# A change to a kernel

A Trainium2 kernel in Tile. Each change is traced through the code before it is run; then its result is given, and at the end why.

## The inputs

From the reference program:

~~~python
kernel_name = 'mk_conv_preact_d2_conv_nchw256_f8a961'
def setup_inputs(seed: int = 0):
    np.random.seed(seed)
    _w = jnp.asarray
    def _rec_inputs():
        import jax
        import jax.numpy as jnp
        _gk = jax.random.key(seed)
        x = -0.0002928 + 1 * jax.random.normal(jax.random.fold_in(_gk, 1), (4, 256, 64, 64), jnp.float32)
        return x
    x = _rec_inputs()
    def _L0_conv_setup():
        import jax, jax.numpy as jnp
        import numpy as np
        from jax import lax
        NUM_HEADS = 8
        HEAD_DIM = 32
        DIM = NUM_HEADS * HEAD_DIM
        SR = 2
        B, H, W = (4, 64, 64)
        key = jax.random.key(seed)
        ks = jax.random.split(key, 6)
        x = jax.random.normal(ks[0], (B, DIM, H, W), dtype=jnp.float32)
        Wq = jax.random.normal(ks[1], (DIM, DIM), dtype=jnp.float32) * (1.0 / np.sqrt(DIM))
        Wk = jax.random.normal(ks[2], (DIM, DIM, SR, SR), dtype=jnp.float32) * (1.0 / np.sqrt(DIM * SR * SR))
        Wv = jax.random.normal(ks[3], (DIM, DIM, SR, SR), dtype=jnp.float32) * (1.0 / np.sqrt(DIM * SR * SR))
        rel_h = jax.random.normal(ks[4], (1, NUM_HEADS, HEAD_DIM, 1, H // SR), dtype=jnp.float32)
        rel_w = jax.random.normal(ks[5], (1, NUM_HEADS, HEAD_DIM, W // SR, 1), dtype=jnp.float32)
        return {'x': x, 'Wq': Wq, 'Wk': Wk, 'Wv': Wv, 'rel_h': rel_h, 'rel_w': rel_w}
    _L0_conv_all = _L0_conv_setup()
    _L0_conv_in = {k: v for k, v in _L0_conv_all.items() if k in ('Wq', 'Wk', 'Wv', 'rel_h', 'rel_w', )}
    del _L0_conv_all
    def _L1_conv_setup():
        import jax, jax.numpy as jnp
        import numpy as np
        from jax import lax
        DIM = 256
        NUM_HEADS = 8
        AREA = 4
        HEAD_DIM = DIM // NUM_HEADS
        def _conv1x1(x, w, b):
            return jnp.einsum('bchw,oc->bohw', x, w) + b[None, :, None, None]
        def _dwconv7(x, w, b):
            y = lax.conv_general_dilated(x, w, window_strides=(1, 1), padding=[(3, 3), (3, 3)], dimension_numbers=('NCHW', 'OIHW', 'NCHW'), feature_group_count=x.shape[1])
            return y + b[None, :, None, None]
        key = jax.random.key(seed)
        ks = jax.random.split(key, 7)
        B, C, H, W = (4, DIM, 64, 64)
        x = jax.random.normal(ks[0], (B, C, H, W), dtype=jnp.float32)
        s = 0.02
        w_qkv = jax.random.normal(ks[1], (3 * C, C), dtype=jnp.float32) * s
        b_qkv = jnp.zeros((3 * C,), dtype=jnp.float32)
        w_pe = jax.random.normal(ks[2], (C, 1, 7, 7), dtype=jnp.float32) * s
        b_pe = jnp.zeros((C,), dtype=jnp.float32)
        w_proj = jax.random.normal(ks[3], (C, C), dtype=jnp.float32) * s
        b_proj = jnp.zeros((C,), dtype=jnp.float32)
        return {'x': x, 'w_qkv': w_qkv, 'b_qkv': b_qkv, 'w_pe': w_pe, 'b_pe': b_pe, 'w_proj': w_proj, 'b_proj': b_proj}
    _L1_conv_all = _L1_conv_setup()
    _L1_conv_in = {k: v for k, v in _L1_conv_all.items() if k in ('w_qkv', 'b_qkv', 'w_pe', 'b_pe', 'w_proj', 'b_proj', )}
    del _L1_conv_all
    return {
        "x": x,
        "L0_conv_Wq": _L0_conv_in["Wq"],
        "L0_conv_Wk": _L0_conv_in["Wk"],
        "L0_conv_Wv": _L0_conv_in["Wv"],
        "L0_conv_rel_h": _L0_conv_in["rel_h"],
        "L0_conv_rel_w": _L0_conv_in["rel_w"],
        "L1_conv_w_qkv": _L1_conv_in["w_qkv"],
        "L1_conv_b_qkv": _L1_conv_in["b_qkv"],
        "L1_conv_w_pe": _L1_conv_in["w_pe"],
        "L1_conv_b_pe": _L1_conv_in["b_pe"],
        "L1_conv_w_proj": _L1_conv_in["w_proj"],
        "L1_conv_b_proj": _L1_conv_in["b_proj"],
    }
~~~

## The kernel

This version passes the check below. Parts that the changes do not touch are left out, as marked.

~~~python
from collections import deque
from contextlib import ExitStack
import concourse.bass as bass
import concourse.tile as tile
from concourse import mybir
from concourse.masks import make_identity
from concourse._compat import with_exitstack
FP = mybir.dt.float32
I32 = mybir.dt.int32
AF = mybir.ActivationFunctionType
ALU = mybir.AluOpType
AX = mybir.AxisListType
P = 128
B, C, HH, WW = 4, 256, 64, 64
N = HH * WW
CT = C // P
NH, HD = 8, 32
NAREA = 4
TA = N // NAREA
RA = HH // NAREA
MK = 1024
NKT = MK // P
CH = 512
NCH = N // CH
RC = CH // WW
HALO = 3
RH = HH // 2
PW = WW + 2 * HALO
RP = RA + 2 * HALO
XP = WW + 8
TY, TX, NY, XT, NP, TC = 16, 2, 4, WW // 2 + 4, 88, 8
BY, BX = 2 * 16 + 5, 2 + 7
NTAP = 49
EPS = 1e-5
SCALE = HD ** -0.5
MAX_STEPS = [[0, 1], [2, 3], [4], [5], [6], [7], [], []]
LIMIT = 1e25
PB = 6
BLOCKS = [("A", b) for b in range(B)] + [("B", b) for b in range(B)]
UNITS = 2 * NCH
PHASES = -(-2 * len(BLOCKS) * UNITS * NKT // 3)
# ... lines 42 to 59 left out
):
    nc = tc.nc
    V, S, G, T = nc.vector, nc.scalar, nc.gpsimd, nc.tensor
    const = ctx.enter_context(tc.tile_pool(name="const", bufs=1))
    pool = ctx.enter_context(tc.tile_pool(name="work", bufs=1))
    psum = ctx.enter_context(tc.tile_pool(name="psum", bufs=1, space=bass.MemoryType.PSUM))
    dram = ctx.enter_context(tc.tile_pool(name="dram", bufs=1, space=bass.MemoryType.DRAM))
    xv = x.rearrange("b (t p) n -> b p t n", p=P)
    ov = out.rearrange("b (t p) n -> b p t n", p=P)
    xmid = [[dram.tile([P, CT, CH], FP, name=f"xmid_{b}_{c}") for c in range(NCH)] for b in range(B)]
    vala = [[dram.tile([4, HD, NH, 4 * TX, XT], FP, name=f"vala_{b}_{a}") for a in range(NAREA)] for b in range(B)]
    vals = [dram.tile([HH + 2 * HALO, TX, C, XT], FP, name=f"vals_{b}") for b in range(B)]
    conv = [dram.tile([C, HD, NY, WW // TX], FP, name=f"conv_{b}") for b in range(B)]
    bands = dram.tile([C // TC, BY, BX, TC], FP, name="bands")
    mats = [dram.tile([NP, 2, TY, TX * TC], FP, name=f"mats_{k}") for k in range(C // TC)]
    def chunk_tile(name):
        return pool.tile([P, CT, CH], FP, tag="chunk", name=name, bufs=6)
    def load_chunk(b, c, name):
        xc = chunk_tile(f"{name}_{b}_{c}")
        nc.sync.dma_start(xc, xv[b][:, :, c * CH : (c + 1) * CH])
        return xc
    first = [pool.tile([P, CT, CH], FP, tag="p", name=f"first_{c}", bufs=PB) for c in range(PB)]
    rest_of_first = pool.tile([P, 4, CH], FP, tag="acc", name="first", bufs=2)
# ... lines 83 to 85 left out
    wq0_sb = const.tile([P, CT, C], FP, name="wq0_sb")
    wkv = const.tile([P, 2, CT, 4, C], FP, tag="wkv", name="wkv")
    wk0_sb, wv0_sb = wkv[:, 0], wkv[:, 1]
    wqkv_sb = const.tile([P, CT, 3, C], FP, name="wqkv_sb")
    wp_sb = const.tile([P, CT, C], FP, name="wp_sb")
# ... lines 91 to 93 left out
    relh_sb = const.tile([P, CT, 32], FP, name="relh_sb")
    relw_sb = const.tile([P, CT, 32], FP, name="relw_sb")
# ... lines 96 to 99 left out
    bqkv_sb = const.tile([P, 3, CT], FP, name="bqkv_sb")
    nc.sync.dma_start(bqkv_sb, bqkv.rearrange("k (t p) -> p k t", p=P))
    bpe_sb = const.tile([P, CT], FP, name="bpe_sb")
    nc.sync.dma_start(bpe_sb, bpe.rearrange("(t p) -> p t", p=P))
    bproj_sb = const.tile([P, CT], FP, name="bproj_sb")
    nc.sync.dma_start(bproj_sb, bproj.rearrange("(t p) -> p t", p=P))
    gmat = const.tile([P, P // 8, 8], FP, name="gmat")
# ... lines 107 to 116 left out
    neghalf = const.tile([P, CT], FP, name="neghalf")
    G.memset(neghalf, -0.5)
    ones = const.tile([P, HD], FP, name="ones")
    G.memset(ones, 1.0)
    eps = const.tile([P, 1], FP, name="eps")
    G.memset(eps, EPS)
    sums = const.tile([P, 2, len(BLOCKS) * UNITS], FP, name="sums")
    def product(out, lhsT, rhs, start, stop):
        for i in range(4):
            cols = slice(HD * i, HD * i + HD)
            T.matmul(out[cols, :], lhsT=lhsT[:, cols], rhs=rhs, start=start, stop=stop)
    def ps_banks(n, name):
        return psum.tile([P, 2, CH], FP, tag=f"s{n}", name=name, bufs=1)
    turn = [0]
    def ps_pair(name):
        turn[0] += 1
        return ps_banks(turn[0] % 3, name)
    def ps_side(name):
        if now[0] < 0:
            return ps_pair(name)[:, 0, :]
        return psum.tile([P, CH], FP, tag="side", name=name, bufs=1)
    plan = {}
    def at(g, j, f):
        g, j = g + int(j // NKT), int(j % NKT)
        plan.setdefault((g, j), []).append(f)
    side, quick = deque(), deque()
    now, last = [-1], len(BLOCKS) * UNITS * NKT
    def task(parts, f, *args):
        side.append([parts, f(*args), False])
    def soon_tasks(tasks):
        for n, (parts, f, *args) in enumerate(tasks):
            side.insert((1 if side and side[0][2] else 0) + n, [parts, f(*args), False])
    def advance():
        side[0][0] -= 1
        side[0][2] = True
        next(side[0][1], None)
        if side[0][0] == 0:
            side.popleft()
    def need(made, key):
        while key not in made:
            advance()
        return made[key]
    def begun():
        return bool(side) and side[0][2]
    def soon(f):
        if now[0] < 0:
            f()
        else:
            quick.append(f)
    stats, norms = {}, {}
    def stats_of(key):
        if key not in stats:
            stats[key] = pool.tile([P, CT, NCH, 6], FP, tag="st", name=f"st_{key[0]}{key[1]}", bufs=2)
        return stats[key]
    def plan_norm(key, g, j):
        name = f"{key[0]}{key[1]}"
        made = {}
        def aggregate():
            for tag, cols in (("mv", 2), ("gmean", 1), ("dev", 1), ("gvar", 1)):
                shape = [P, CT, cols] if cols > 1 else [P, CT]
                made[tag] = pool.tile(shape, FP, tag=tag, name=f"{tag}_{name}", bufs=2)
            mv = made["mv"]
            for t in range(CT):
                V.bn_aggr(out=mv[:, t, :], in_=stats[key][:, t].rearrange("p c s -> p (c s)"))
        def means():
            mv, mean, dev = made["mv"], made["gmean"], made["dev"]
            ps = ps_side(f"gm_{name}")[:, :CT]
            T.matmul(ps, lhsT=gmat, rhs=mv[:, :, 0], start=True, stop=True)
            S.copy(mean, ps)
            V.tensor_sub(dev, mv[:, :, 0], mean)
            V.tensor_mul(dev, dev, dev)
            V.tensor_add(dev, dev, mv[:, :, 1])
        def variances():
            ps = ps_side(f"gv_{name}")[:, :CT]
            T.matmul(ps, lhsT=gmat, rhs=made["dev"], start=True, stop=True)
            S.activation(made["gvar"], ps, AF.Identity, bias=eps)
            norm = pool.tile([P, 2, CT], FP, tag="norm", name=f"norm_{name}", bufs=8)
            shift, rstd = norm[:, 0, :], norm[:, 1, :]
            G.tensor_tensor(rstd, made["gvar"], neghalf, ALU.pow)
            G.tensor_tensor(shift, made["gmean"], rstd, ALU.mult)
            G.tensor_scalar(shift, shift, -1.0, None, ALU.mult)
            norms[key] = shift, rstd
# ... lines 199 to 201 left out
    def normalize(key, dst, src, t, by_vector=False):
        while key not in norms:
            while begun():
                advance()
            quick.popleft()()
        shift, rstd = norms[key]
        if by_vector:
            V.tensor_scalar(dst, src, rstd[:, t : t + 1], shift[:, t : t + 1], ALU.mult, ALU.add)
            return
        S.activation(dst, src, AF.Identity, bias=shift[:, t : t + 1], scale=rstd[:, t : t + 1])
    qs, ks, vs, atts, dens, avs = {}, {}, {}, {}, {}, {}
    spare = []
    def k_tile(key):
        return pool.tile([P, 2, MK], FP, tag="k", name="k_" + "_".join(map(str, key)), bufs=2)
    def v_tile(key):
        return pool.tile([P, NKT, C], FP, tag="v", name="v_" + "_".join(map(str, key)), bufs=2)
    HC = CH // 2
    accs, made_p = {}, {}
    in_bank, bank_count = tc.alloc_semaphore("in_bank"), [0]
    def acc_of(g):
        if g not in accs:
            accs[g] = pool.tile([P, 4, CH], FP, tag="acc", name="acc", bufs=2)
        return accs[g]
    def pair_of(h):
        return slice(2 * (h % 2), 2 * (h % 2) + 2)
    def acc_half(g, u):
        return acc_of(g).rearrange("p (l b) (u n) -> p u b l n", l=2, u=2)[:, u]
    def parts_of(f):
        full, half = (3 * f + 1) // 2, (3 * f // 2 + 1, 0) if f % 2 == 0 else (3 * f // 2, 1)
        return (full if full < last else None), (half if half[0] < last else None)
    def score_product(out, s, h, cols):
        g, j = divmod(s, NKT)
        rows, unit = slice(HD * h, HD * h + HD), units[g]
        return T.matmul(
            out, lhsT=unit[2]()[rows, unit[0], j * P : (j + 1) * P], rhs=unit[1]()[rows, cols], start=True, stop=True
        )
    def scores(f):
# ... lines 239 to 241 left out
        def half_product(h):
            u = half[1]
            return score_product(
                c[:, h // 2, HC * (h % 2) : HC * (h % 2) + HC], half[0], h, slice(HC * u, HC * u + HC)
            )
# ... lines 247 to 259 left out
        def exp_full(n):
            g, j = divmod(full, NKT)
            if j == 0:
                p = acc_of(g)[:, pair_of(n), :]
            else:
                p = pool.tile([P, 2, CH], FP, tag="p", name="p", bufs=PB)
            made_p[full, n] = p
            S.activation(p, (a, b)[n], AF.Exp, scale=SCALE)
        def exp_half():
            if half is None:
                return
            (g, j), u = divmod(half[0], NKT), half[1]
            if j == 0:
                p = acc_half(g, u)
            else:
                p = pool.tile([P, 2, CH], FP, tag="p", name="p", bufs=PB).rearrange("p b (l n) -> p b l n", l=2)
            made_p[half[0], 2 + u] = p
            S.activation(p, c.rearrange("p b (l n) -> p b l n", l=2), AF.Exp, scale=SCALE)
# ... lines 278 to 291 left out
    def add_up(s, n):
        g = s // NKT
        p, acc = made_p[s, n], acc_of(g)
        to = acc[:, pair_of(n), :] if n < 2 else acc_half(g, n - 2)
        V.tensor_add(to, to, p)
    def divisors(g, *extra):
        dens[g] = ps_side("den") if g < len(units) - 1 else ps_pair("den")[:, 0, :]
        acc = accs.pop(g)
        sets = [lambda h: acc[:, 2 * (h % 2) + h // 2, :]] + [lambda h: made_p[s, h % 2][:, h // 2, :] for s in extra]
        for n, p in enumerate(sets):
            for h in range(4):
                T.matmul(
                    dens[g][HD * h : HD * h + HD, :], lhsT=ones, rhs=p(h),
                    start=(n == 0), stop=(n == len(sets) - 1),
                )
    def divide(g, unit):
        if g == len(units) - 1:
            rb = pool.tile([P, CH], FP, tag="p", name="rb", bufs=PB)
            V.reciprocal(rb, dens[g])
            V.tensor_mul(unit[4]()[:, unit[0], :], avs.pop(g), rb)
            spare.extend((dens.pop(g), rb))
            return
        den_sb = pool.tile([P, CH], FP, tag="cout", name="den_sb", bufs=2)
        few = pool.tile([P, 2, CH // HD], FP, tag="few", name="few", bufs=2)
        rows = dram.tile([4, CH], FP, tag="rows", name=f"rows_{g}", bufs=4)
        S.copy(den_sb, dens.pop(g))
        G.dma_start(rows, den_sb[0:P:HD, :])
        G.dma_start(few[:, 0, :], rows.rearrange("h (q n) -> (h q) n", n=CH // HD))
        made = {}
        def reciprocals():
            rb = made["rb"] = pool.tile([P, CH], FP, tag="rb", name="rb", bufs=1)
            recs = dram.tile([4, CH], FP, tag="recs", name=f"recs_{g}", bufs=4)
            V.reciprocal(few[:, 1, :], few[:, 0, :])
            V.tensor_reduce(sums[:, :, g], few, AX.X, ALU.add)
            G.dma_start(recs.rearrange("h (q n) -> (h q) n", n=CH // HD), few[:, 1, :])
            for h in range(4):
                G.dma_start(rb[HD * h : HD * h + HD, :], recs[h : h + 1, :].to_broadcast([HD, CH]))
        def multiply():
            V.tensor_mul(unit[4]()[:, unit[0], :], avs.pop(g), made["rb"])
        at(*((g + 2, 0) if g < len(units) - 2 else (g + 1, 6)), reciprocals)
        at(*((g + 3, 0) if g < len(units) - 3 else (g + 2, 6) if g < len(units) - 2 else (g + 2, 0)), multiply)
    def att_of(key):
        if key not in atts:
            atts[key] = pool.tile([P, CT, CH], FP, tag="att", name="att_" + "_".join(map(str, key)), bufs=1)
        return atts[key]
    def plan_a(b, u, prep):
# ... lines 338 to 341 left out
        def look(c):
            seen[c] = first[c] if b == 0 else load_chunk(b, c, "xs")
        def add_stats(c):
            for t in range(CT):
                V.bn_stats(out=stats_of(key)[:, t, c, :], in_=seen[c][:, t, :])
        taps = {}
        def load(a):
            areas[a] = [first[2 * a + half] if b == 0 else load_chunk(b, 2 * a + half, "xa") for half in range(2)]
        def make_taps(a, n):
            t, i, half = n // 4, n // 2 % 2, n % 2
            if n == 0:
                h = pool.tile([P, CT, TA], FP, tag="h", name=f"taps_{b}_{a}", bufs=3)
# ... lines 354 to 381 left out
        def make_v(a, m):
            if "v" not in taps:
                taps["v"] = v_tile(key)
            v, ps = taps["v"], ps_side(f"v0ps_{b}_{a}_{m}")[:, :C]
            for n in range(8):
                t, i, w = n // 4, n // 2 % 2, n % 2
                product(
                    ps, lhsT=taps[a][:, t, i, w, m * P : (m + 1) * P], rhs=wv0_sb[:, t, 2 * i + w, :],
                    start=(n == 0), stop=(n == 7),
                )
                if n % 2 and n < 7:
                    yield
            S.copy(v[:, 2 * a + m, :], ps)
            if a == NAREA - 1 and m == 1:
                vs[key] = v
# ... lines 397 to 400 left out
        for a in range(NAREA):
# ... lines 402 to 405 left out
            for n in range(2):
                at(0, int(NKT * (g + 0.6 * n)), lambda a=a, n=n: task(4, make_k, a, n))
                at(0, int(NKT * (g + 0.6 * n + 1.2)), lambda a=a, n=n: task(4, make_v, a, n))
        xcs, hqs, made_q = {}, {}, {}
        def fetch(c):
            hqs[c] = load_chunk(b, c, "hq")
        def norm_chunk(c, t):
            normalize(key, hqs[c][:, t, :], hqs[c][:, t, :], t)
        def make_q(c, qd):
            if qd == 0:
                made_q[c] = pool.tile([P, 2, CH], FP, tag="q", name=f"q0_{b}_{c}", bufs=2)
            hq, ps = hqs[c], ps_side(f"q0ps_{b}_{c}_{qd}")
            for t in range(CT):
                product(
                    ps, lhsT=wq0_sb[:, t, qd * P : (qd + 1) * P], rhs=hq[:, t, :], start=(t == 0), stop=(t == CT - 1)
                )
                if t == 0:
                    yield
            S.copy(made_q[c][:, qd, :], ps)
            if qd == 1:
                qs["A", b, c] = made_q.pop(c)
                hqs.pop(c)
        def load_residual(c):
            xcs[c] = load_chunk(b, c, "xc")
        def add_residual(c):
            V.tensor_add(xcs[c], xcs[c], atts["A", b, c])
        def store_chunk(c):
            xc = xcs.pop(c)
            for t in range(CT):
                V.bn_stats(out=stats_of(("B", b))[:, t, c, :], in_=xc[:, t, :])
            nc.sync.dma_start(xmid[b][c], xc)
        for c in range(NCH):
            g = u + 2 * c
            at(g - 3, 4, lambda c=c: fetch(c))
            for t in range(CT):
                at(g - 2, 1 + 2 * t, lambda c=c, t=t: norm_chunk(c, t))
            for qd in range(2):
                at(g - 2, 4, lambda c=c, qd=qd: task(2, make_q, c, qd))
            at(g + 3, 0, lambda c=c: load_residual(c))
            at(g + 4, 1, lambda c=c: add_residual(c))
            at(g + 4, 2, lambda c=c: store_chunk(c))
        return [
            (
                n % 2,
                lambda n=n: need(qs, ("A", b, n // 2))[:, n % 2, :],
                lambda: need(ks, key),
                lambda: need(vs, key),
                lambda n=n: att_of(("A", b, n // 2)),
            )
            for n in range(UNITS)
        ]
    def plan_b(b, u):
        key = ("B", b)
        hs = {}
        def load(a):
            hs[a] = pool.tile([P, CT, TA], FP, tag="h", name=f"h1_{b}_{a}", bufs=3)
            for half in range(2):
                nc.sync.dma_start(hs[a][:, :, half * CH : (half + 1) * CH], xmid[b][2 * a + half])
        def norm(a, t):
            normalize(key, hs[a][:, t, :], hs[a][:, t, :], t)
        kvs, vcs = {}, {}
        def make_k(a, qd, half):
            if qd == 0 and half == 0:
                kvs["k"] = k_tile(("B", b, a))
            k, ps = kvs["k"], ps_side(f"k1ps_{b}_{a}_{qd}_{half}")
            for t in range(CT):
                product(
                    ps, lhsT=wqkv_sb[:, t, 1, qd * P : (qd + 1) * P],
                    rhs=hs[a][:, t, half * CH : (half + 1) * CH], start=(t == 0), stop=(t == CT - 1),
# ... lines 475 to 483 left out
        def load_v(a, n):
            vcs[a, n] = pool.tile([P, 2, 4 * TX, XT], FP, tag="vc", name=f"vc_{b}_{a}_{n}", bufs=4)
            nc.sync.dma_start(vcs[a, n], vala[b][a][:, :, 2 * n : 2 * n + 2].rearrange("t c h f x -> (t c) h f x"))
        def make_v(a, n):
            if n == 0:
                kvs["v"] = v_tile(("B", b, a))
            v, vc = kvs["v"], vcs.pop((a, n))
            V.transpose(
                out=v[:, :, 2 * n * HD : 2 * (n + 1) * HD].rearrange("p j (h x) -> p h j x", h=2),
                in_=vc[:, :, :, 1 : 1 + WW // TX],
            )
            if n == 3:
                vs["B", b, a] = v
        def make_q(c, qd):
            if qd == 0:
                kvs["q"] = pool.tile([P, 2, CH], FP, tag="q", name=f"q1_{b}_{c}", bufs=2)
            q, ps = kvs["q"], ps_side(f"q1ps_{b}_{c}_{qd}")
            for t in range(CT):
                product(
                    ps, lhsT=wqkv_sb[:, t, 0, qd * P : (qd + 1) * P],
                    rhs=hs[c // 2][:, t, (c % 2) * CH : (c % 2 + 1) * CH],
                    start=(t == 0), stop=(t == CT - 1),
                )
                if t == 0:
                    yield
            S.activation(q[:, qd, :], ps, AF.Identity, bias=bqkv_sb[:, 0, qd : qd + 1])
            if qd == 1:
                qs["B", b, c] = q
        for a in range(NAREA):
            g = u + 4 * a
            at(g - 6, 3, lambda a=a: load(a))
            for t in range(CT):
                at(g - 5, 2 + 3 * t, lambda a=a, t=t: norm(a, t))
            for n in range(4):
                at(g - 4, 1 + 4 * n, lambda a=a, n=n: task(2, make_k, a, n // 2, n % 2))
            for n in range(4):
                at(g - 3, 1 + 2 * n, lambda a=a, n=n: load_v(a, n))
                at(g - 2, 1 + 2 * n, lambda a=a, n=n: make_v(a, n))
        for c in range(NCH):
            for qd in range(2):
                at(u + 2 * c - 2, 4, lambda c=c, qd=qd: task(2, make_q, c, qd))
        rest, made_x = {}, {}
        def load_residual(c):
            made_x[c] = chunk_tile(f"xm_{b}_{c}")
            nc.sync.dma_start(made_x[c], xmid[b][c])
        def load_rest(c, t):
            if t == 0:
                rest[c] = chunk_tile(f"cv_{b}_{c}")
            cv = rest[c]
            for y in range(c * RC, (c + 1) * RC):
                n, r = y // TY, TY - 1 - y % TY
                nc.sync.dma_start(
                    cv[:, t, :].rearrange("p (f r x) -> p r f x", f=TX, r=RC)[:, y - c * RC],
                    conv[b][t * P : (t + 1) * P, r * TX : (r + 1) * TX, n, :],
                )
        def by_column(a):
            return a.rearrange("p (f q) -> p q f", f=TX)
        def add_conv(c, ts=range(CT)):
            cv, att = rest[c], atts["B", b, c]
            for t in ts:
                V.scalar_tensor_tensor(
                    by_column(cv[:, t, :]), by_column(cv[:, t, :]), bpe_sb[:, t : t + 1],
                    att[:, t, :].rearrange("p (q f) -> p q f", f=TX), ALU.add, ALU.add,
                )
        def project(c, to):
            cv, ps = rest[c], ps_side(f"ops_{b}_{c}_{to}")
            for t in range(CT):
                product(
                    ps, lhsT=wp_sb[:, t, to * P : (to + 1) * P], rhs=cv[:, t, :], start=(t == 0), stop=(t == CT - 1)
                )
                if t == 0:
                    yield
# ... lines 556 to 561 left out
        def project_last(c):
# ... lines 563 to 574 left out
            within = pool.tile([P, 2 * len(units)], FP, tag="p", name="within", bufs=PB)
            V.tensor_scalar(within, sums.rearrange("p k g -> p (k g)"), LIMIT, None, ALU.is_le)
            least = pool.tile([P, 1], FP, tag="least", name="least", bufs=1)
# ... lines 578 to 586 left out
        for c in range(NCH):
# ... lines 588 to 598 left out
            at(g, j, lambda c=c: add_conv(c))
            at(g, j + 2, lambda c=c: soon_tasks([(2, project, c, to) for to in range(CT)]))
        return [
            (
# ... lines 603 to 610 left out
    def plan_zeros(g):
        def zeros():
            width = vals[0][0].rearrange("f c x -> (f c x)").shape[0] // P
            zero = pool.tile([P, max(3 * width, BY * BX * C // P)], FP, tag="rows", name="zero", bufs=2)
            V.memset(zero, 0.0)
            flat = bands.rearrange("k y x c -> (k y x c)").rearrange("(p n) -> p n", p=P)
            nc.sync.dma_start(flat, zero[:, : flat.shape[1]])
            for b in range(B):
                for lo, hi in ((0, HALO), (HALO + HH, HH + 2 * HALO)):
                    nc.sync.dma_start(
                        vals[b][lo:hi].rearrange("r f c x -> (r f c x)").rearrange("(p n) -> p n", p=P),
                        zero[:, : (hi - lo) * width],
                    )
        def taps():
            tap = pool.tile([NTAP, C], FP, tag="cout", name="tap", bufs=2)
            nc.sync.dma_start(tap, wpe.rearrange("c k -> k c"))
            for n in range(7):
                nc.sync.dma_start(
                    bands[:, TY - 1 : TY + 6, TX + 5 - n, :].rearrange("k y c -> y k c"),
                    tap[n : n + 43 : 7, :].rearrange("y (k c) -> y k c", c=TC),
                )
        made = {}
        def matrices(k, dcs):
            if k not in made:
                made[k] = pool.tile([NP, 2, TY, TX * TC], FP, tag="band", name=f"made_{k}", bufs=2)
            band = made[k]
            for dc in dcs:
                p = NP // 2 * (dc // 2 % 2) + dc % 2
                nc.sync.dma_start(
                    band[p : p + 2 * (TY + 6) - 1 : 2, dc // 4],
                    bass.AP(
                        tensor=bands.tensor, offset=bands.offset + (k * BY * BX + TX + 5 - dc) * TC,
                        ap=[[BX * TC, TY + 6], [BX * TC, TY], [1, TX * TC]],
                    ),
                )
            if TX + 5 in dcs:
                nc.sync.dma_start(mats[k], made.pop(k))
        at(g, 0, zeros)
        at(g, 4, taps)
        for k in range(C // TC):
            for n in range(TX + 6):
                at(g + 1, 8 * k + n, lambda k=k, n=n: matrices(k, [n]))
    stored = {}
    def plan_values(b, c, start):
        made = {}
        def load():
            made["h"] = chunk_tile(f"hv_{b}_{c}")
            nc.sync.dma_start(made["h"], xmid[b][c])
        def norm(t):
            normalize(("B", b), made["h"][:, t, :], made["h"][:, t, :], t)
        def values(t):
            vout = pool.tile([P, RC, TX, XT], FP, tag="vout", name=f"vout_{b}_{c}_{t}", bufs=2)
            V.memset(vout[:, :, :, 0], 0.0)
            V.memset(vout[:, :, :, 1 + WW // TX :], 0.0)
            h = made["h"]
            ps = ps_side(f"vals_ps_{b}_{c}_{t}")
            for tt in range(CT):
                product(
                    ps, lhsT=wqkv_sb[:, tt, 2, t * P : (t + 1) * P], rhs=h[:, tt, :],
                    start=(tt == 0), stop=(tt == CT - 1),
                )
                if tt == 0:
                    yield
            S.activation(
                vout[:, :, :, 1 : 1 + WW // TX], ps.rearrange("p (r x f) -> p r f x", r=RC, f=TX), AF.Identity,
                bias=bqkv_sb[:, 2, t : t + 1],
            )
            for n in range(2):
                nc.sync.dma_start(
                    vala[b][c // 2][2 * (c % 2) + n, :, 4 * t : 4 * t + 4].rearrange("c h f x -> h c (f x)"),
                    vout[:, 4 * n : 4 * n + 4].rearrange("p r f x -> p (r f x)"),
                )
            out = vout.rearrange("p r f x -> p r (f x)")
            for f in range(TX):
                at_row = (1 - f) * (XT - 1)
                nc.sync.dma_start(
                    vals[b][HALO + c * RC : HALO + (c + 1) * RC, f, t * P : (t + 1) * P, :].rearrange("r p x -> p r x"),
                    out[:, :, at_row : at_row + XT],
                )
            if t == CT - 1:
                stored[b, c] = True
        when = int(start * NKT)
        at(0, when - 3, load)
        for t in range(CT):
            at(0, when + 5 + t, lambda t=t: norm(t))
        for t in range(CT):
            at(0, when + 7, lambda t=t: task(2, values, t))
    loaded = {}
    shares = deque((b, k) for b in range(B) for k in range(C // TC))
    def load_share(must):
# ... lines 701 to 710 left out
        if b and (b * (C // TC) + k) % 3 == 2:
            place = const.tile([P, 2 * CT * 4 * C], FP, tag="wkv", name=f"share_{b}_{k}")
# ... lines 713 to 715 left out
        else:
            band = pool.tile([NP, 2, TY, TX * TC], FP, tag="band", name=f"band_{b}_{k}", bufs=2)
            xs = pool.tile([NP, 2, NY, TC, XT], FP, tag="rows", name=f"rows_{b}_{k}", bufs=2)
# ... lines 719 to 729 left out
    def convolve(b, n):
# ... lines 731 to 740 left out
                            ),
                            lhsT=band[:, half].rearrange("p y (x c) -> p (y x) c", c=TC)[:, :, 4 * i + m],
                            rhs=xs[:, half, :, 4 * i + m, : WW // TX], start=(half == 0), stop=(half == 1),
                        )
            if k == 0:
                load_share(False)
                yield
        out = pool.tile([P, 4, size], FP, tag="cout", name=f"cout_{b}_{n}", bufs=2)
        S.copy(out.rearrange("p i y -> p (i y)"), ps)
        nc.sync.dma_start(
            conv[b][16 * n : 16 * n + 16].rearrange("(i c) m y x -> (c m) i (y x)", i=4), out
        )
        load_share(False)
        yield
    def plan_conv(b, n, start):
        when = int(start * NKT)
        room = 3 if b else 2
        for _ in range(room if n == 0 else 0):
            at(0, when - 8, lambda: len(loaded) < room and load_share(True))
        at(0, when, lambda: task(2, convolve, b, n))
    units = []
    for i, (layer, b) in enumerate(BLOCKS):
        u = i * UNITS
        if layer == "A":
            units += plan_a(b, u, u - UNITS)
            plan_norm(("B", b), u + UNITS + 2, 3)
        else:
            units += plan_b(b, u)
    plan_zeros(2)
    for b in range(B):
        for c in range(NCH):
            plan_values(b, c, (18.4, 42, 54.5, 67)[b] + (2.0, 1.5, 1.3, 2.2)[b] * c)
        for n in range(C // 16):
            plan_conv(b, n, (36, 58, 75.5, 93.5)[b] + (1.36, 1.06, 1.1, 1.1)[b] * n)
    def do(g, j):
        for f in plan.pop((g, j), []):
            f()
    for g, j in sorted(k for k in plan if k[0] < 0):
        do(g, j)
        while side:
            advance()
    engines = mybir.EngineType
    ctx.enter_context(
        tc.manual_schedule(engines={engines.PE, engines.Activation, engines.DVE, engines.Pool, engines.SP})
    )
    final = len(units) - 1
    av_of, weights_left, sums_left, opened = {}, {}, {}, set()
    to_add, to_divide = deque(), deque()
    def accumulate(s, u):
        g = s // NKT
        if g not in weights_left:
            av_of[g] = psum.tile([P, CH], FP, tag="av", name="av", bufs=1)
            weights_left[g] = 2 * NKT
        weighted(s, av_of[g], u)
        weights_left[g] -= 2 if u is None else 1
        if weights_left[g] <= 2 * (NKT - 1):
            opened.add(g)
    def evict(g):
        if weights_left[g] == 0 and g in av_of:
            avs[g] = pool.tile([P, CH], FP, tag="av", name="av_sb", bufs=2)
            S.copy(avs[g], av_of.pop(g))
    def add_ready():
        for _ in range(len(to_add)):
            s, n = to_add.popleft()
            g = s // NKT
            if s % NKT and g not in opened:
                to_add.append((s, n))
                continue
            if s % NKT and s != last - 1:
                add_up(s, n)
            sums_left[g] = sums_left.get(g, 2 * NKT) - 1
            if sums_left[g] == 0:
                to_divide.append(g)
    def side_parts(budget):
        mine, done = side[0] if side else None, 0
        while done < budget and side and side[0] is mine:
            advance()
            done += 1
        return done
    def boundary(parts):
        return next((n for n in range(1, len(parts)) if parts[n][0] // NKT != parts[0][0] // NKT), 0)
    f = step = 0
    before = []
    while f < PHASES or before or plan or side or quick or to_add or to_divide:
        now[0] = step
        exps = scores(f) if f < PHASES else [lambda: None] * 3
        mine = []
        if f < PHASES:
            full, half = parts_of(f)
            mine = sorted(([half] if half else []) + [(full, None)], key=lambda b: b[0])
        due = bool(to_divide)
        exps[0]()
        add_ready()
        due = bool(to_divide) if f >= PHASES else due
        exps[1]()
        cut = boundary(before)
        for s, u in before[:cut]:
            accumulate(s, u)
        if cut:
            evict(before[0][0] // NKT)
        exps[2]()
        waiting = sum(n for n, *_ in side)
        if due and not begun():
            g = to_divide.popleft()
            divisors(g, *([last - 1] if g == final else []))
            if g < final:
                divide(g, units[g])
            waiting = 0
        elif cut or waiting > 4 or due or f >= PHASES:
            side_parts(2)
        elif boundary(mine):
            side_parts(1 if begun() else 2 if waiting >= 4 else 0)
        else:
            side_parts(1)
        for s, u in before[cut:]:
            accumulate(s, u)
        add_ready()
        if f >= PHASES:
            side_parts(2)
        if before:
            evict(before[-1][0] // NKT)
        if quick and not begun():
            quick.popleft()()
        while step < -(-3 * (f + 1) // 2):
            do(*divmod(step, NKT))
            step += 1
        before = mine
        to_add.extend((s, n) for s, u in mine for n in ((0, 1) if u is None else (2 + u,)))
        f += 1
class PairUnit:
    def __init__(self, group, qd, s):
        self.group, self.qd, self.s = group, qd, s
@with_exitstack
def general_path(
    ctx: ExitStack,
    tc: tile.TileContext,
    x: bass.AP,
    wq0: bass.AP,
    wk0: bass.AP,
    wv0: bass.AP,
    relh: bass.AP,
# ... lines 882 to 889 left out
):
    nc = tc.nc
    V, S, G, T = nc.vector, nc.scalar, nc.gpsimd, nc.tensor
    const = ctx.enter_context(tc.tile_pool(name="gconst", bufs=1))
    pool = ctx.enter_context(tc.tile_pool(name="gwork", bufs=1))
    psum = ctx.enter_context(tc.tile_pool(name="gpsum", bufs=1, space=bass.MemoryType.PSUM))
    xv = x.rearrange("b (t p) n -> b p t n", p=P)
    ov = out.rearrange("b (t p) n -> b p t n", p=P)
    def load_x(b):
        tiles = []
        for a in range(NAREA):
            xt = pool.tile([P, CT, TA], FP, tag="x", name=f"x_{a}", bufs=5)
            nc.sync.dma_start(xt, xv[bass.ds(b, 1)].rearrange("o p t n -> p (o t) n")[:, :, a * TA : (a + 1) * TA])
            tiles.append(xt)
        return tiles
    wq0_sb = const.tile([P, CT, C], FP, name="wq0_sb")
    wk0_sb = const.tile([P, CT, 4, C], FP, name="wk0_sb")
    wv0_sb = const.tile([P, CT, 4, C], FP, name="wv0_sb")
    wqkv_sb = const.tile([P, CT, 3, C], FP, name="wqkv_sb")
    wp_sb = const.tile([P, CT, C], FP, name="wp_sb")
# ... lines 910 to 912 left out
    relh_sb = const.tile([P, CT, 32], FP, name="relh_sb")
    relw_sb = const.tile([P, CT, 32], FP, name="relw_sb")
# ... lines 915 to 918 left out
    wpe_sb = const.tile([P, CT, 49], FP, name="wpe_sb")
    G.dma_start(wpe_sb, wpe.rearrange("(t p) k -> p t k", p=P))
    bqkv_sb = const.tile([P, 3, CT], FP, name="bqkv_sb")
    G.dma_start(bqkv_sb, bqkv.rearrange("k (t p) -> p k t", p=P))
    bpe_sb = const.tile([P, CT], FP, name="bpe_sb")
    G.dma_start(bpe_sb, bpe.rearrange("(t p) -> p t", p=P))
    bproj_sb = const.tile([P, CT], FP, name="bproj_sb")
    G.dma_start(bproj_sb, bproj.rearrange("(t p) -> p t", p=P))
    bv_row = const.tile([1, C], FP, name="bv_row")
    G.dma_start(bv_row, bqkv[2:3, :])
    ident = const.tile([P, P], FP, name="ident")
    make_identity(nc, ident)
    gmat = const.tile([P, P // 8, 8], FP, name="gmat")
# ... lines 932 to 941 left out
    neghalf = const.tile([P, CT], FP, name="neghalf")
    G.memset(neghalf, -0.5)
    ones_row = const.tile([1, P], FP, name="ones_row")
    G.memset(ones_row, 1.0)
    def ps_small(name):
        return psum.tile([P, CH], FP, tag="m", name=name, bufs=1)
    def ps_wide(name):
        return psum.tile([P, 2, CH], FP, tag="s", name=name, bufs=3)
    def ps_any(name, wide):
        return ps_wide(name)[:, 0, :] if wide else ps_small(name)
    bv_bc = const.tile([P, C], FP, name="bv_bc")
# ... lines 953 to 955 left out
    def stats_tile(name):
        return pool.tile([P, CT, 2 * NAREA, 6], FP, tag="st", name=name, bufs=2)
    def add_stats(st, xt, a, half):
        for t in range(CT):
            V.bn_stats(out=st[:, t, 2 * a + half, :], in_=xt[:, t, half * CH : (half + 1) * CH])
    def group_stats(st, name):
        mv = pool.tile([P, CT, 2], FP, tag="mv", name=f"mv_{name}", bufs=2)
# ... lines 963 to 966 left out
        mean = pool.tile([P, CT], FP, tag="gmean", name=f"gmean_{name}", bufs=2)
        V.tensor_copy(mean, mean_ps[:, :CT])
        dev = pool.tile([P, CT], FP, tag="dev", name=f"dev_{name}", bufs=2)
# ... lines 970 to 974 left out
        var = pool.tile([P, CT], FP, tag="gvar", name=f"gvar_{name}", bufs=2)
        V.tensor_scalar_add(var, var_ps[:, :CT], EPS)
        rstd = pool.tile([P, CT], FP, tag="rstd", name=f"rstd_{name}", bufs=2)
        G.tensor_tensor(rstd, var, neghalf, ALU.pow)
        return mean, rstd
    def normed(xtiles, mean, rstd, r0, r1, name):
        h = pool.tile([P, CT, RP * WW], FP, tag="h", name=f"h_{name}", bufs=2)
# ... lines 982 to 992 left out
    def pair_tiles(tag, cols, bufs, name):
        return [pool.tile([P, cols], FP, tag=tag, name=f"{name}_{s}", bufs=bufs) for s in range(2)]
    def k_tiles(name):
        tiles = pair_tiles("k", MK, 6, name)
        for kt in tiles:
            G.memset(kt[32:33, :], 1.0)
            G.memset(kt[96:97, :], 1.0)
        return tiles
    def v_tile(name):
        v = pool.tile([P, NKT, NH // 2, 3, HD], FP, tag="v", name=name, bufs=2)
        for kt in range(NKT):
            G.memset(v[:, kt, :, 1, :], 1.0)
        return v
    def by_head_pairs(ap):
        return ap.rearrange("p (g e d) -> p g e d", e=2, d=HD)
    def spread_heads(tiles, cols, ps, bias):
        for i in range(4):
            dst = tiles[i % 2][64 * (i // 2) : 64 * (i // 2) + 32, cols]
            rows = slice(32 * i, 32 * i + 32)
            if bias is None:
                (S.copy if i < 2 else V.tensor_copy)(dst, ps[rows, :])
            elif i < 2:
                S.activation(dst, ps[rows, :], AF.Identity, bias=bias[rows, :])
            else:
                V.tensor_scalar_add(dst, ps[rows, :], bias[rows, :])
    def project_heads(tiles, cols, w, h, hcols, bias, name, wide=False):
        ps = ps_any(name, wide)
        for t in range(CT):
            T.matmul(ps, lhsT=w[:, t, :], rhs=h[:, t, hcols], start=(t == 0), stop=(t == CT - 1))
        spread_heads(tiles, cols, ps, bias)
    def max_item(u, n):
        qt, half = n // 2, n % 2
        if n == 0:
            u.mx = pool.tile([P, 4, 2, 2], FP, tag="mx", name="mx", bufs=2)
# ... lines 1027 to 1035 left out
    def max_join(u):
        u.nm = pool.tile([P, 4, 2], FP, tag="nm", name="nm", bufs=2)
        V.tensor_reduce(u.nm, u.mx, AX.X, ALU.max, negate=True)
    def max_rows(u):
        ps = ps_small("nm_rows")
        for i in range(2):
            r = 32 + 64 * i
            for qt in range(4):
                T.matmul(
                    ps[r : r + 1, qt * P : (qt + 1) * P],
                    lhsT=u.nm[:, qt, i : i + 1], rhs=ident, start=True, stop=True,
                )
            S.copy(u.q[r : r + 1, :], ps[r : r + 1, :])
    def probs(u, kt):
        s = ps_wide("s_exp")
        for i in range(2):
            rows = slice(64 * i, 64 * i + 33)
            T.matmul(
                s[:, i, :], lhsT=u.k[rows, kt * P : (kt + 1) * P], rhs=u.q[rows, :],
                start=True, stop=True,
            )
        p = pool.tile([P, 2, CH], FP, tag="p", name="p", bufs=3)
        S.activation(p, s, AF.Exp, scale=SCALE)
        return p
    def weighted(u, av, kt, p):
        for i in range(2):
            T.matmul(
                av[64 * i : 64 * i + 64, :], lhsT=u.v[:, kt, 2 * u.qd + i, u.s : u.s + 2, :],
                rhs=p[:, i, :], start=(kt == 0), stop=(kt == NKT - 1),
            )
    def divide(u, av):
        rc = pool.tile([P, CH], FP, tag="rc", name="rc", bufs=2)
        for i in range(2):
            o = slice(64 * i + 32 * u.s, 64 * i + 32 * u.s + 32)
            d = slice(64 * i + 32 - 32 * u.s, 64 * i + 64 - 32 * u.s)
            V.reciprocal(rc[o, :], av[d, :])
            row = 32 * (u.s + 2 * i)
            V.tensor_mul(u.att[row : row + 32, u.qd, :], av[o, :], rc[o, :])
    def attend(groups, side):
        units = [PairUnit(g, g % 2, s) for g in range(len(groups)) for s in range(2)]
        def open_unit(u):
            q, k, u.v_of, u.att_of = groups[u.group]()
            u.q, u.k = q[u.s], k[u.s]
# ... lines 1079 to 1083 left out
        for ui, u in enumerate(units):
            nx = units[ui + 1] if ui + 1 < len(units) else None
            u.v, u.att = u.v_of(), u.att_of()
            av = psum.tile([P, CH], FP, tag="av", name="av", bufs=1)
# ... lines 1088 to 1110 left out
    def att_tile(name):
        return pool.tile([P, CT, CH], FP, tag="att", name=name, bufs=3)
    def layer0(b, xs):
# ... lines 1114 to 1120 left out
        for a in range(NAREA):
            h = pool.tile([P, CT, RP * WW], FP, tag="h", name=f"h_0kv_{a}", bufs=2)
# ... lines 1123 to 1130 left out
            for qd in range(2):
# ... lines 1132 to 1138 left out
                kp = pool.tile([P, CH], FP, tag="rc", name="kp", bufs=2)
# ... lines 1140 to 1159 left out
        def make_h(a):
            hs[a] = normed(xs, mean, rstd, a * RA, (a + 1) * RA, f"0_{a}")
        def make_q(g, wide=False):
            c, qd = g // 2, g % 2
            qs[g] = pair_tiles("q", CH, 4, f"q0_{g}")
            project_heads(
                qs[g], slice(0, CH), wq0_sb[:, :, qd * P : (qd + 1) * P], hs[c // 2],
                slice((c % 2) * CH, (c % 2 + 1) * CH), None, f"q0ps_{g}", wide,
            )
        def att_of(c):
            if c not in atts:
                atts[c] = att_tile(f"att0_{c}")
            return atts[c]
        def add_residual(c):
            a, half = c // 2, c % 2
            xc = xs[a][:, :, half * CH : (half + 1) * CH]
            G.tensor_tensor(xc, xc, atts[c], ALU.add)
        def finish(c):
            add_stats(st1, xs[c // 2], c // 2, c % 2)
# ... lines 1179 to 1185 left out
        for g in range(1, ngroups):
            side[2 * g - 2].append(lambda g=g: make_q(g))
        for c in range(7):
            side[4 * c + 4].append(lambda c=c: add_residual(c))
            side[4 * c + 5].append(lambda c=c: finish(c))
        make_h(0)
        make_q(0, True)
        attend(groups, side)
        add_residual(7)
        finish(7)
        return st1
    def layer1(b, xs, st):
        mean, rstd = group_stats(st, f"1")
        hs, qs, ks, vs, atts, pads, accs = {}, {}, {}, {}, {}, {}, {}
        def rows_of(a):
            return max(0, a * RA - HALO), min(HH, (a + 1) * RA + HALO)
        def make_h(a):
            hs[a] = normed(xs, mean, rstd, *rows_of(a), f"1_{a}")
        def own(a, c0, n):
            off = (a * RA - rows_of(a)[0]) * WW + c0
            return slice(off, off + n)
        def make_q(g, wide=False):
            a, half, qd = g // 4, g // 2 % 2, g % 2
            qs[g] = pair_tiles("q", CH, 4, f"q1_{g}")
            project_heads(
                qs[g], slice(0, CH), wqkv_sb[:, :, 0, qd * P : (qd + 1) * P], hs[a],
                own(a, half * CH, CH), bqkv_sb[:, 0, qd : qd + 1], f"q1ps_{g}", wide,
            )
        def make_k(a, qd, half, wide=False):
            if half == 0:
                ks[a, qd] = k_tiles(f"k1_{a}_{qd}")
            project_heads(
                ks[a, qd], slice(half * CH, (half + 1) * CH), wqkv_sb[:, :, 1, qd * P : (qd + 1) * P],
                hs[a], own(a, half * CH, CH), bqkv_sb[:, 1, qd : qd + 1],
                f"k1ps_{a}_{qd}_{half}", wide,
            )
        def make_v(a, m, wide=False):
            if m == 0:
                vs[a] = v_tile(f"v1_{a}")
            ps = ps_any(f"v1ps_{a}_{m}", wide)
            for n in range(2):
                for t in range(CT):
                    T.matmul(
                        ps[:, n * C : (n + 1) * C], lhsT=hs[a][:, t, own(a, (2 * m + n) * P, P)],
                        rhs=wqkv_sb[:, t, 2, :], start=(t == 0), stop=(t == CT - 1),
                    )
            for n in range(2):
                V.tensor_add(
                    vs[a][:, 2 * m + n, :, 0::2, :], by_head_pairs(ps[:, n * C : (n + 1) * C]),
                    by_head_pairs(bv_bc),
                )
        def make_pad(a, t):
            r0, r1 = rows_of(a)
            pad = pool.tile([P, RP, PW], FP, tag=f"pad{t}", name=f"pad_{a}_{t}", bufs=1)
# ... lines 1240 to 1257 left out
        def tap(a, n):
            dy, dx = n // 7, n % 7
            if n == 0:
                for t in range(CT):
                    accs[a, t] = pool.tile([P, TA], FP, tag=f"acc{t}", name=f"acc_{a}_{t}", bufs=1)
# ... lines 1263 to 1270 left out
            tmp = pool.tile([P, TA], FP, tag="tmp", name="tmp", bufs=2)
            S.activation(tmp.rearrange("p (r w) -> p r w", w=WW), src[1], AF.Copy, scale=w[1])
            G.tensor_tensor(accs[a, 1], accs[a, 1], tmp, ALU.add)
        def att_of(c):
            if c not in atts:
                atts[c] = att_tile(f"att1_{c}")
            return atts[c]
# ... lines 1278 to 1316 left out
        for g in range(1, ngroups):
            side[2 * g - 2].append(lambda g=g: make_q(g))
        for a in range(NAREA):
            u0 = 8 * a
# ... lines 1321 to 1325 left out
        for half in range(2):
            make_k(0, 0, half, True)
        make_q(0, True)
        for m in range(4):
            make_v(0, m, True)
# ... lines 1331 to 1336 left out
def two_attention_layers(tc: tile.TileContext, *args: bass.AP):
    nc = tc.nc
    with tc.tile_pool(name="verdict", bufs=1) as pool:
        bad = pool.tile([1, 1], I32, name="bad")
        direct_path(tc, *args, bad)
        count = nc.values_load(
            bad, min_val=0, max_val=P, skip_runtime_bounds_check_because="a count of partitions"
        )
        with tc.If(count > 0):
            general_path(tc, *args)
# ... lines 1347 to 1349 left out
):
# ... lines 1351 to 1369 left out
    args = [
        nc.dram_tensor(f"in_{k}", v.shape, mybir.dt.from_np(v.dtype), kind="ExternalInput").ap()
        for k, v in given.items()
    ]
    args.append(nc.dram_tensor("out_0", (B, C, N), FP, kind="ExternalOutput").ap())
# ... lines 1375 to 1379 left out
~~~

## The check

Each version is built for the chip and then run in the instruction-level simulator with its race detector on. The run must end, and the outputs must be finite and agree with the reference within bounds. A version can fail by a data race, a semaphore race, a deadlock, NaN or inf, wrong values, a read of memory that it has not written, or a refusal by the build. The simulator fills memory that was never written with NaN and refuses most reads of bytes that still belong to an earlier tile. Tile gives a tile its slot at its first write; tiles of one tag take their slots in the order in which the code first writes them, while other ready work may be reordered; a deadlock over slots is found when the kernel is built.

## Change 1, to the kernel above

~~~diff
--- before.py
+++ after.py
@@ -439,8 +439,7 @@
             at(g - 3, 4, lambda c=c: fetch(c))
             for t in range(CT):
                 at(g - 2, 1 + 2 * t, lambda c=c, t=t: norm_chunk(c, t))
-            for qd in range(2):
-                at(g - 2, 4, lambda c=c, qd=qd: task(2, make_q, c, qd))
+            at(g - 2, 4, lambda c=c: soon_tasks([(2, make_q, c, qd) for qd in range(2)]))
             at(g + 3, 0, lambda c=c: load_residual(c))
             at(g + 4, 1, lambda c=c: add_residual(c))
             at(g + 4, 2, lambda c=c: store_chunk(c))
@@ -520,8 +519,7 @@
                 at(g - 3, 1 + 2 * n, lambda a=a, n=n: load_v(a, n))
                 at(g - 2, 1 + 2 * n, lambda a=a, n=n: make_v(a, n))
         for c in range(NCH):
-            for qd in range(2):
-                at(u + 2 * c - 2, 4, lambda c=c, qd=qd: task(2, make_q, c, qd))
+            at(u + 2 * c - 2, 4, lambda c=c: soon_tasks([(2, make_q, c, qd) for qd in range(2)]))
         rest, made_x = {}, {}
         def load_residual(c):
             made_x[c] = chunk_tile(f"xm_{b}_{c}")
@@ -769,9 +767,9 @@
     plan_zeros(2)
     for b in range(B):
         for c in range(NCH):
-            plan_values(b, c, (18.4, 42, 54.5, 67)[b] + (2.0, 1.5, 1.3, 2.2)[b] * c)
+            plan_values(b, c, 18.4 + 23.4 * b + 1.4 * c)
         for n in range(C // 16):
-            plan_conv(b, n, (36, 58, 75.5, 93.5)[b] + (1.36, 1.06, 1.1, 1.1)[b] * n)
+            plan_conv(b, n, 30.6 + 23.4 * b + 0.7 * n)
     def do(g, j):
         for f in plan.pop((g, j), []):
             f()
@@ -847,7 +845,7 @@
                 divide(g, units[g])
             waiting = 0
         elif cut or waiting > 4 or due or f >= PHASES:
-            side_parts(2)
+            side_parts(4 if waiting > 8 else 2)
         elif boundary(mine):
             side_parts(1 if begun() else 2 if waiting >= 4 else 0)
         else:
~~~

### Trace

1. The diff by hunk:
 - A-layer `make_q`: `task` becomes `soon_tasks`, moving `q`, chunk and PSUM `side` uses forward.
 - B-layer `make_q`: the same.
 - `plan_values`: starts 18.4, 41.8, 65.2, 88.6, spacing 1.4. Touches `chunk`, `vout`, `vala`, `vals`.
 - `plan_conv`: starts 30.6, 54.0, 77.4, 100.8, spacing 0.7. Touches `band`, SBUF `rows`-named tiles, `wkv`, `cout`, `conv`.
 - `side_parts(2)` becomes 4 when `waiting > 8`.

2. A-layer q. Can it run before its normalized input? `norm_chunk` is planned at (g-2,1) and (g-2,3), the insertion at (g-2,4). `soon_tasks` inserts both in order, behind a begun task. `make_q(c,0)` creates `made_q[c]`, and `make_q(c,1)` pops it. The begun task keeps the single `side` bank until it ends. This holds.

3. B-layer q. `hs[c//2]` is loaded at u+4a-6 and normalized by (u+4a-5,5); the first q is at (u+4a-2,4). Tag `q` has two slots: for c=2 the insertion is at u+2, and tile c=0 served units u and u+1, whose scores are already emitted. No overwrite.

4. Four parts at once. `side[0] is mine` stops at one task, so a two-part task gives two parts and `make_k` four. The `side` bank is still handed over task by task.

5. Values times. Are `xmid` and the norm ready? Block A0 stores c=7 at (18,2); values load c=0 at int(147.2)-3=144, that is (18,0), and reads `xmid[0][0]`, stored at (4,2). For c=7, 28.2 is later than 18. A3 stores end at 66, values b=3 start at 88.6. They end near 99, and B3 loads `vala` from 109. Ordered with room.

6. `wkv` reuse. The first share on it is 32+0, 32%3=2, at b=1, near 53. A3 needs its k and v from unit 48, so the weights' readers come earlier. It closes.

7. Convolution b=0 against its matrices. `matrices(k,[n])` is planned at (3, 8k+n): k=0 in unit 3, k=26 in unit 29, k=31 in unit 34, its store at (34,7). Before, convolution started at 36 and its prefetch at (35,0), after the last store. Now `when=int(244.8)=244`, prefetch at 236 = (29,4). Is `mats[k]` written before its share load? Share 0 was stored in unit 3; share 31 loads about unit 40, stored at 34. Data order is kept.

8. Slots are another matter. `made_{k}` and `band_{b}_{k}` share tag "band", bufs=2. At (29,4), `made_26` was first written at (29,0) and its last write and its store to `mats[26]` are at (29,7). Two `load_share(True)` calls ask for `band_0_0` and `band_0_1`, since room is 2. If both are accepted, that is three live tiles on two slots. The refusal conditions of `load_share` are left out, as is its DMA engine; nearby transfers of this kind use `nc.sync`.

9. Who can release a slot? `made_26` releases after its store, which is later on the same SP queue than the waiting write of `band_0_1` if that load is on SP. `band_0_0` releases after convolution 0 reads it on PE, queued at (30,4) behind other tasks. So SP stands still until PE gets there, about one unit later.

10. Can PE get there? `manual_schedule` fixes the streams of PE, Activation, DVE, Pool and SP. The Trainium skill's PSUM page says ScalarE and VectorE queues are strict FIFO. SP loads after the blocked one include further `load_chunk` transfers: statistics and areas of later A blocks (times left out), `load_residual(6)` of A1 at (31,0), whose `add_residual` is on VectorE at (32,1). A VectorE instruction waiting for such a load stops `add_up`, which stops release of the six `p` slots, then the exponentials, then scores on PE, then the convolution. That is a cycle if any such load falls in the window.

11. The pressure repeats. `made_27` to `made_31` start at units 30 to 34 while convolutions 0 to 4 run at 30.6, 31.3, 32, 32.7, 33.4 with bands prefetched. Each new `made` tile can wait for a band whose reader is later, holding the fetches at (31,4) and (33,4) behind it. Normalizing the first at (32,1) is on ScalarE, in front of the next exponentials.

12. Later convolutions: b=3 ends near 111.3 instead of 110, and B3 starts at 112. Its `load_rest` times are left out; margin shrinks, no fault shown.

13. Forecast: reads and writes keep their data order, but the old schedule kept matrix building and convolution apart on a two-slot tag and the new one overlaps them for five units. A slot cycle found at build is the most likely first failure, with the guard in `load_share` unseen.

Verdict before the run: it deadlocks (chance of passing: 17 in 100).

### Result

The version deadlocked.

~~~text
DeadlockException: Deadlock detected!
Tile band_0_1_8440 (needed by I-8442, InstDMACopy from kernel.py::718) is waiting for a slot of tag 'band' of pool 'work' (bufs=2); all of that tag's slots are held by band_0_0_8433, made_26_8174.
Tile p_8690 (needed by I-8691, InstActivation from kernel.py::267) is waiting for a slot of tag 'p' (without tag= or offset=, a tile's tag is its name) of pool 'work' (bufs=6); all of that tag's slots are held by p_8613, p_8618, p_8620, p_8649, p_8654, p_8656.
Tile s_8719 (needed by I-8720, InstMatmult from kernel.py::235) is waiting for a slot of tag 's1' of pool 'psum' (bufs=1); all of that tag's slots are held by s_8679.
If the tiles on a line above must be live at the same time, raise bufs= for their tag or give some of them another tag.
  line 1373, in kernel: with tile.TileContext(nc) as tc:
~~~

## Trying a fix

Steps 8 to 10 found this. `band_0_1` waits while `band_0_0` and `made_26` hold tag 'band' (bufs=2); six `p` tiles and `s1` follow. The `plan_conv` line set it off. Image 0's prefetch must follow `made_31`'s store at (34,7); later images have no matrix building beside them.

~~~diff
--- before.py
+++ after.py
@@ -770,5 +770,5 @@
             plan_values(b, c, 18.4 + 23.4 * b + 1.4 * c)
         for n in range(C // 16):
-            plan_conv(b, n, 30.6 + 23.4 * b + 0.7 * n)
+            plan_conv(b, n, max(36, 30.6 + 23.4 * b) + 0.7 * n)
     def do(g, j):
         for f in plan.pop((g, j), []):
~~~

Image 0 now prefetches at (35,0), after every `made` tile has been stored, so its two bands find both slots free of matrices. Its last convolution is planned at 46.5, before image 1's prefetch at 53. Starts 54.0, 77.4 and 100.8 stay. The risks are the short gap from the last values tasks to those prefetches, six `chunk` slots under denser values, and image 3's late finish; the first deadlock could have hidden any of them. Chance of passing: 64 in 100.

The patched version passed the check.

The run confirms that the patched plan builds and passes, though not on a chip. The patch cures the fault by keeping image 0's bands out of the matrix building. "must follow" is too strong: giving the matrices a tag of their own, if SBUF has the room, is another place to mend, not run here. "After every `made` tile has been stored" and "find both slots free of matrices" hold for the order of issue only: a store issued just before the prefetch may still be in flight, and the band that takes its slot then waits for it, which closes no cycle. It gives up the change's earlier start for image 0 and its overlap with the builder; later starts and the spacing of 0.7 stay.

## Why change 1 failed

Tiles of one SBUF or PSUM pool that share a tag share its slots, whatever their names, and Tile grants them in the order of first writes. A request is safe when everything that frees its slot can run before the waiting instruction and before whatever stands behind it in a fixed queue. Before the change, image 0's prefetch was planned after the last matrix store, so no band's request stood ahead of an instruction that frees a matrix.

On a chip. The build stops while the instructions are being ordered, so no program exists and nothing reaches a chip.

The trace in hindsight. The forecast was right. Step 8 decided it, and the result settles its doubt whether both prefetches are accepted.

Step 4 is false in "`make_k` four" as a general statement: that holds for layer A's `task(4, make_k, a, n)`, while layer B queues `task(2, make_k, ...)`.

Step 7's "Data order is kept" was argued for `mats` only. The last `values` tasks of b=0 are queued at (29,0), four steps before the failing version's prefetch, and how `load_share` guards its rows is left out. The patched version puts that prefetch at (35,0), so its pass does not test the short gap for image 0. Images 1 to 3 keep gaps of four or five steps there, and they passed.

Step 6's "near 53" dates only the forced prefetch. `convolve` also calls `load_share(False)` on the one deque `shares`, so the first share on `wkv` could be asked for when the b=0 convolutions end, after 41.1, or after 46.5 in the patched version. Whether it is accepted there is in left-out lines, so that step's margin was not shown.

Steps 8 to 10 rested partly on left-out lines of `load_share` and `plan_a`; which load closes the cycle through `p` stays open. The later collisions of step 11 were not run; in the patched version the last matrix store is planned before the first band is requested.

To carry over. When start times in a hand-ordered plan move, compute the first and last use of every family of tiles under the shared tag, and check that, for each request beyond the free slots, some slot is freed by instructions that neither stand behind the request on its queue nor wait, through other queues, for it or for ones that do.
